# A change to a kernel

A Trainium2 kernel in raw Bass. Each change is traced through the code before it is run; then its result is given, and at the end why.

## The inputs

The reference program's inputs, by name, type and shape:

~~~text
x: float32 [32, 128, 128]
ctx_1024: float32 [32, 77, 128]
L0_xattn_Wq: float32 [128, 128]
L0_xattn_bq: float32 [128]
L0_xattn_Wk: float32 [128, 128]
L0_xattn_bk: float32 [128]
L0_xattn_Wv: float32 [128, 128]
L0_xattn_bv: float32 [128]
L0_xattn_Wo: float32 [128, 128]
L0_xattn_bo: float32 [128]
L0_ffn_Wg: float32 [8, 128]
L0_ffn_W1: float32 [8, 256, 128]
L0_ffn_b1: float32 [8, 256]
L0_ffn_W2: float32 [8, 256, 128]
L0_ffn_b2: float32 [8, 256]
L0_ffn_W3: float32 [8, 128, 256]
L0_ffn_b3: float32 [8, 128]
L1_xattn_Wq: float32 [128, 128]
L1_xattn_bq: float32 [128]
L1_xattn_Wk: float32 [128, 128]
L1_xattn_bk: float32 [128]
L1_xattn_Wv: float32 [128, 128]
L1_xattn_bv: float32 [128]
L1_xattn_Wp: float32 [128, 128]
L1_xattn_bp: float32 [128]
L1_ffn_rW: float32 [128, 8]
L1_ffn_rb: float32 [8]
L1_ffn_W1: float32 [8, 128, 512]
L1_ffn_b1: float32 [8, 512]
L1_ffn_W2: float32 [8, 512, 128]
L1_ffn_b2: float32 [8, 128]
L1_ffn_sW1: float32 [2, 128, 512]
L1_ffn_sb1: float32 [2, 512]
L1_ffn_sW2: float32 [2, 512, 128]
L1_ffn_sb2: float32 [2, 128]
~~~

## The kernel

This version passes the check below. Parts that the changes do not touch are left out, as marked.

~~~python
import numpy as np
import concourse.bass as bass
from concourse import mybir
from contextlib import ExitStack
F32 = mybir.dt.float32
F32R = mybir.dt.float32r
BF16 = mybir.dt.bfloat16
F16 = mybir.dt.float16
I32 = mybir.dt.int32
ALU = mybir.AluOpType
ACT = mybir.ActivationFunctionType
AX = mybir.AxisListType
P = 128
NT = 32
NK = 77
H = 16
DH = P // H
HG = 4
NG = H // HG
E = 8
TOPK = 2
NSH = 2
NPAIR = NT * TOPK
BLK = 256
NB = (NPAIR * P + E * (BLK - 1)) // BLK
F0, F1 = 256, 512
UP = 512
# ... lines 28 to 32 left out
WSC = NSH * B1 + NSH * NC1 + NSH
WMAX = max(W0C, W1C)
NWB = 5
NXR = 8
AHEAD = NXR - 2
NYB = 4
NQ = -(-2 * NB // NYB)
ROW = P + 2
NTOK = NT * P
PITCH = NTOK + BLK
ND = NB - TOPK * NTOK // BLK
NPAD = E + ND
GT = 4
NGRP = NT // GT
CT = GT
NCH = NT // CT
NPS = CT * TOPK
HALF = H // 2
SPAN = HALF * NK
NCK = -(-SPAN // P)
VB = 2 * 6 * 32
V_STAGE = 2 * GT * VB
KVC = P + 2 * H
NC1S = NSH * (F1 // P)
SCALE = float(1.0 / np.sqrt(np.float32(DH)))
EPS = 1e-5
BIG = 3.0e38
K_ID = 0
K_TRI = K_ID + P
K_PAIR = K_TRI + P
K_SAME = K_PAIR + P
K_BD = K_SAME + P
K_H16 = K_BD + P
K_H4 = K_H16 + H
K_REV = K_H4 + HG
K_LT = K_REV + E
K_LE = K_LT + E * E
K_TILE = K_LE + E * E
K_BASE = K_TILE + NB
K_N = K_BASE + E
D_X = GT * 6 * 32
D_N = D_X + GT * P
# ... lines 75 to 92 left out
def chunk_of(b):
    return b % 3 + 2 * (b // 3)
# ... lines 95 to 103 left out
NVP = len(value_pieces())
NVA = 4
NEARLY = 3
U_LAST = NGRP - 1
SETS = ((0, 3), (3, 5), (5, NGRP))
# ... lines 109 to 121 left out
def after(eng, sem, count):
    if isinstance(count, int) and count <= 0:
        return
    eng.wait_ge(sem, count)
def live(n):
    return 0 <= n < NGRP
W_K0 = 4
W_Q0 = W_K0 + P
W_HEAD = W_Q0 + P
# ... lines 131 to 138 left out
W_N = W_R1 + E
def build(nc, a, out):
    ctx = ExitStack()
    with ctx:
        sems = {}
        def S(name):
            if name not in sems:
                sems[name] = ctx.enter_context(nc.semaphore(name))
            return sems[name]
        def sb(name, shape, dt=F32):
            return ctx.enter_context(nc.sbuf_tensor(name, shape, dt))
# ... lines 150 to 155 left out
        sb2 = sb("sb2", [P, 1])
        cst = sb("cst", [P, K_N])
        wa = sb("wa", [P, W_N])
        wq0, wk0, wv0, wo0 = (wa[:, i:i + P] for i in (W_Q0, W_K0, W_V0, W_O0))
# ... lines 160 to 168 left out
        ones_row = sb("ones_row", [1, P])
        ident = cst[:, K_ID:K_TRI]
        kvm_all = sb("kvm_all", [P, NT * KVC])
        wide = [sb(f"wide{g}", [P, 512]) for g in range(NG)]
# ... lines 173 to 244 left out
        pairs = [ctx.enter_context(nc.psum_tensor(f"pair{i}", [P, 1024], F32)) for i in range(4)]
        bank = [p[:, i * 512:(i + 1) * 512] for p in pairs for i in range(2)]
        nums = pairs[1][:].rearrange("p (t c) -> p t c", t=GT)
        xs_dram = [nc.dram_tensor(f"xs_sorted{l}", (E * PITCH + ND * BLK, ROW), F32).ap() for l in range(2)]
        y_dram = [nc.dram_tensor(f"y_tok{l}", (TOPK * NTOK + NPAD * BLK, P), F32).ap() for l in range(2)]
        block = ctx.enter_context(nc.Block())
        def vm(u, t):
            at = (GT * (u % 2) + t) * VB
            return w_all[:, at:at + VB]
        def vm_count(n):
            return 16 * (NVP * n - NVA) if n > 0 else 0
        def value_stage(u):
            at = V_STAGE + u % 2 * GT * P
            return w_all[0:NK, at:at + GT * P]
        def kvm(g):
            return kvm_all[:, g * GT * KVC:(g + 1) * GT * KVC].rearrange("p (t c) -> p t c", t=GT)
        def unit_columns(n):
            return (3, NCK - 3)[n % 2] * P
        def rdx_bank(u):
            return 7 if u == U_LAST else 6
        def proj_bank(u):
            return 5 if u == U_LAST else 6
        def kept_bank(u):
            return 5 if u == U_LAST else 6
        def logit_bank(u):
            return 7 if u == U_LAST else 6
        def rank_bank(l):
            return bank[6 + l]
        def chunk(w, c, n):
            return w[:, c * n:(c + 1) * n]
        @block.sync
        def _(sp):
            def inputs(t0, t1, name):
                sp.dma_start(x_sb[:, t0:t1, :], a["x"][t0:t1].rearrange("b s d -> s b d")).then_inc(S(name), 16)
            def row(i, n, name):
                sp.dma_start(bias[:, i, :], a[n].partition_broadcast(P)).then_inc(S(name), 16)
            def contexts(t0, t1, name):
                sp.dma_start(ctx_all[:, t0 * NK:t1 * NK].rearrange("d (t k) -> d t k", k=NK),
                             a["ctxT"][t0:t1].rearrange("t d k -> d t k")).then_inc(S(name), 16)
# ... lines 284 to 287 left out
            def values(u):
                sp.wait_ge(S("v_kept"), u + 1)
                after(sp, S("pvn_done"), GT * (u - 1))
                at = GT * (u % 2) * VB
                blocks = w_all[:, at:at + GT * VB].rearrange("p (x c) -> p x c", c=VB // 2)
                stage = value_stage(u).rearrange("k (x c) -> k x c", c=P // 2)
                for h, k0, k1, r0, col in value_pieces()[0:NVP if u else NVP - NVA]:
                    sp.dma_start(blocks[r0:r0 + k1 - k0, :, col:col + DH], stage[k0:k1, :, h * DH:(h + 1) * DH])\
                        .then_inc(S("vm_ready"), 16)
# ... lines 297 to 313 left out
                def block_weights(u):
                    after(sp, S("y_sum"), u - NWB + 1)
                    b = u - l * NB
                    e = sp.value_load(e_i[0:1, 0, b:b + 1], min_val=0, max_val=E - 1)
                    sp.dma_start(w_blk[u % NWB][:, 0:wc], wsrc[bass.ds(e, 1)].rearrange("o p c -> p (o c)"))\
                        .then_inc(S(f"w_in{u % NWB}"), 16)
# ... lines 320 to 330 left out
                def tail_rows(k):
                    r = sp.value_load(tail_i[0:1, k:k + 1], min_val=0, max_val=(E - 1) * PITCH + NTOK)
                    sp.dma_start(xs_dram[l][bass.ds(r, BLK), :], a["pads"][k]).then_inc(S("xs_padded"), 16)
# ... lines 334 to 361 left out
            def results(l, c, name, groups):
                for g in groups:
                    r = c * NTOK + g * GT * P
                    sp.dma_start(xa[:, GT * g:GT * (g + 1), c, 0:P],
                                 y_dram[l][r:r + GT * P, :].rearrange("(t p) d -> p t d", p=P))\
                        .then_inc(S(f"{name}{g}"), 16)
# ... lines 368 to 371 left out
        def _(pool):
# ... lines 373 to 384 left out
            def link(ins):
                links[0] += 1
                ins.then_inc(S("pool_link"), 1)
                pool.wait_ge(S("pool_link"), links[0])
# ... lines 389 to 413 left out
            def attention0():
# ... lines 415 to 420 left out
                def keys(u):
                    pool.wait_ge(S("kf_ready"), u + 1)
                    after(pool, S("s_done"), 2 * GT * (u - 1))
                    for t in range(GT):
                        last = g.tensor_tensor(kblk[u % 2][t].rearrange("p (h k) -> p h k", h=HG),
                                               kf4[:, t * NK:(t + 1) * NK].unsqueeze(1).to_broadcast([P, HG, NK]),
                                               cst[:, K_H4:K_REV].unsqueeze(2).to_broadcast([P, HG, NK]), ALU.mult)
                    last.then_inc(S("kblk_ready"), 1)
                for v in range(-1, NGRP):
# ... lines 430 to 441 left out
                    if v == -1:
                        g.tensor_copy(kvm_all[:].rearrange("p (t c) -> p t c", t=NT)[:, :, P + H:KVC],
                                      cst[:, K_H16:K_H4].unsqueeze(1).to_broadcast([P, NT, H])).then_inc(S("kvm_const"), 1)
                    if live(v - 3):
                        scatter(0, v - 3, 4, 6)
# ... lines 447 to 479 left out
            def rows_sorted(l):
                pool.wait_ge(S("xs_padded"), 16 * (l + 1) * E)
                pool.wait_ge(S(f"rows{l}"), TOPK * 16 * NT)
                g.memset(mark[:], 0.0).then_inc(S("sorted"), 1)
# ... lines 484 to 490 left out
        def _(act):
            s_ = nc.scalar
            def first_row(i, n):
                act.dma_start(bias[:, i, :], a[n].partition_broadcast(P)).then_inc(S("bias_in0"), 16)
            act.dma_start(wa[:, 0:W_HEAD], a["wa"][:, 0:W_HEAD]).then_inc(S("head_in"), 16)
            act.dma_start(cst[:], a["cst"]).then_inc(S("cst_in"), 16)
            act.dma_start(wa[:, W_HEAD:W_N], a["wa"][:, W_HEAD:W_N]).then_inc(S("wa_in"), 16)
            first_row(1, "bo0")
# ... lines 499 to 502 left out
            def copy_out(dst, src):
                return s_.activation(dst, src, ACT.Copy)
            def normed(w, t, dst, src):
                return s_.activation(dst, src, ACT.Identity, bias=nmr4[w][:, t:t + 1], scale=rstd4[w][:, t:t + 1])
            def keep_input(l, u):
                act.wait_ge(S("lne_norm"), NGRP * l + u + 1)
                for t in range(GT):
                    last = normed(1, t, xa[:, GT * u + t, :, 0:P],
                                  x_sb[:, GT * u + t, :].unsqueeze(1).to_broadcast([P, TOPK, P]))
                last.then_inc(S(f"xe_ready{l}"), 1)
            def norm_input(l, u, dst):
                act.wait_ge(S("ln_norm"), NGRP * l + u + 1)
                for t in range(GT):
                    last = normed(0, t, dst[:, t * P:(t + 1) * P], x_sb[:, GT * u + t, :])
                last.then_inc(S(f"xn_ready{l}"), 1)
            def tail_rows(l, k):
                act.wait_ge(S("tails"), l + 1)
                r = act.value_load(tail_i[0:1, k:k + 1], min_val=0, max_val=(E - 1) * PITCH + NTOK)
                act.dma_start(xs_dram[l][bass.ds(r, BLK), :], a["pads"][k]).then_inc(S("xs_padded"), 16)
            def context_values(g):
                act.wait_ge(S("cx_vals"), g + 1)
                copy_out(kvm(g)[0:NK, :, 0:P], bank[2 + g % 2][0:NK, :].rearrange("k (t d) -> k t d", t=GT))\
                    .then_inc(S("cx_v"), 1)
            def context_exp(g):
                act.wait_ge(S("cx_sub"), g + 1)
                s_.activation(cxk[g][0:NK, :], cxk[g][0:NK, :], ACT.Exp).then_inc(S("cx_exp"), 1)
            def attention0():
                def exps(T, gs):
                    for gr in gs:
                        G = NG * T + gr
# ... lines 533 to 538 left out
                def kept_turned(u):
                    act.wait_ge(S("xeT_done0"), u + 1)
                    copy_out(xeT0, bank[kept_bank(u)][:]).then_inc(S("xeT_ready0"), 1)
                def input_turned(u):
                    act.wait_ge(S("xnT_done0"), u + 1)
                    copy_out(xnT0, bank[7][:]).then_inc(S("xnT_ready0"), 1)
                def expanded(u):
                    act.wait_ge(S("rdx_done"), u + 1)
                    copy_out(rdx[:], bank[rdx_bank(u)][:]).then_inc(S("rdx_ready"), 1)
                def key_features(u):
                    act.wait_ge(S("k_done"), u + 1)
                    after(act, S("kblk_ready"), u)
                    s_.activation(kf4[:], bank[7][:, 0:GT * NK], ACT.Identity, bias=qk_col[:, 1:2])\
                        .then_inc(S("kf_ready"), 1)
# ... lines 553 to 558 left out
                def queries(u):
                    act.wait_ge(S("q_done0"), u + 1)
                    after(act, S("s_done"), 2 * GT * (u - 1))
                    s_.activation(qT4[u % 2][:], bank[7][:], ACT.Identity, bias=qk_col[:, 0:1])\
                        .then_inc(S("qT_ready"), 1)
# ... lines 564 to 639 left out
                def turned(done, dst, name, u):
                    act.wait_ge(S(done), u + 1)
                    copy_out(dst, bank[0][:]).then_inc(S(name), 1)
# ... lines 643 to 688 left out
        def _(dve):
            v = nc.vector
            links = [0]
            def link(ins):
                links[0] += 1
                ins.then_inc(S("route"), 1)
                dve.wait_ge(S("route"), links[0])
            def choose(l, c, k):
                ts = slice(c * CT, (c + 1) * CT)
                def over_e(ap):
                    return ap.unsqueeze(2).to_broadcast([P, CT, E])
                rev = cst[:, K_REV:K_LT].unsqueeze(1).to_broadcast([P, CT, E])
                if k == 0:
                    after(dve, S("delta"), NCH * l + c)
                    src = lg[:, ts, :]
                else:
                    src = lg2[:]
                    link(v.scalar_tensor_tensor(src, oh[:, ts, 0, :], -BIG, lg[:, ts, :], ALU.mult, ALU.add))
                link(v.reduce_max(top[:, k, :], src, AX.X))
                link(v.tensor_tensor(eqs[:], src, over_e(top[:, k, :]), ALU.is_equal))
                link(v.tensor_tensor(eqs[:], eqs[:], rev, ALU.mult))
                link(v.reduce_max(first[:, k, :], eqs[:], AX.X))
                link(v.tensor_tensor(oh[:, ts, k, :], rev, over_e(first[:, k, :]), ALU.is_equal))
                if k == 1:
                    after(dve, S("gexp"), NCH * l + c - 1)
                    link(v.tensor_tensor(delta[c % 2][:], top[:, 1, :], top[:, 0, :], ALU.subtract))
                    link(v.tensor_tensor(top[:, 0, :], first[:, 0, :], first[:, 1, :], ALU.is_lt))
                    v.tensor_scalar(high_[c % 2][:], top[:, 0, :], float(NTOK), None, ALU.mult).then_inc(S("delta"), 1)
            def sums(l, c):
                n = NPS * E
                dve.wait_ge(S("colsum"), NCH * l + c + 1)
                v.tensor_copy(csum[0:n, c, :], rank_bank(l)[0:n, 0:1].to_broadcast([n, P])).then_inc(S("csum"), 1)
            def slots(l, c):
                ct = CT
                n = NPS
                ts = slice(c * ct, (c + 1) * ct)
                ex = exd[c % 2][:, 0:ct]
                after(dve, S("slots"), NCH * l + c)
                dve.wait_ge(S("gexp"), NCH * l + c + 1)
                link(v.tensor_scalar(wsum[:, 0:ct], ex, 1.0, None, ALU.add))
                link(v.reciprocal(gate[0][:, ts], wsum[:, 0:ct]))
                link(v.tensor_tensor(gate[1][:, ts], ex, gate[0][:, ts], ALU.mult))
                dve.wait_ge(S("ranks"), NCH * l + c + 1)
                for i, (g0, g1) in enumerate(SETS[:-1]):
                    if g1 == c:
                        link(v.tensor_copy(pre[:, i:i + 1], rank_bank(l)[0:1, E - 1:E]))
                link(v.tensor_tensor(posn[:, 0:n, :], rank_bank(l)[:, 0:n * E].rearrange("p (c e) -> p c e", e=E),
                                     cst[:, K_BASE:K_N].unsqueeze(1).to_broadcast([P, n, E]), ALU.add))
                link(v.tensor_tensor(posn[:, 0:n, :], posn[:, 0:n, :], oh[:, ts, :, :].rearrange("p t c e -> p (t c) e"),
                                     ALU.mult))
                link(v.reduce_sum(slot[:, 0:n], posn[:, 0:n, :], AX.X))
                v.tensor_copy(slot_i[:, c * n:(c + 1) * n], slot[:, 0:n]).then_inc(S("slots"), 1)
            def region_tails(l):
                dve.wait_ge(S("counts"), l + 1)
                link(v.tensor_tensor(tail[:], bank[4 - l][0:1, 0:E], cst[0:1, K_BASE:K_N], ALU.add))
                v.tensor_copy(tail_i[:], tail[:]).then_inc(S("tails"), 1)
            def block_list(l):
                link(v.tensor_scalar(cnt[:], bank[4 - l][:, 0:E], float(BLK - 1), None, ALU.add))
                link(v.tensor_copy(cnt_i[:], cnt[:]))
                link(v.tensor_single_scalar(til_i[:], cnt_i[:], 8, ALU.arith_shift_right))
                link(v.tensor_copy(til[:], til_i[:]))
                tb = til[:].unsqueeze(1).to_broadcast([P, E, E])
                link(v.tensor_tensor(tmp64[:, 0], tb, cst[:, K_LE:K_LE + E * E].rearrange("p (a b) -> p a b", a=E),
                                     ALU.mult))
                link(v.reduce_sum(t_end[:], tmp64[:, 0], AX.X))
                link(v.tensor_tensor(tiles[:], cst[0:1, K_TILE:K_TILE + NB], t_end[0:1, E - 1:E].to_broadcast([1, NB]),
                                     ALU.add))
                link(v.tensor_tensor(ecmp[:], t_end[0:1, :].unsqueeze(1).to_broadcast([1, NB, E]),
                                     tiles[:].unsqueeze(2).to_broadcast([1, NB, E]), ALU.is_le))
                link(v.reduce_sum(erow[:, 0, :], ecmp[:], AX.X))
                link(v.tensor_tensor(ecmp[:], ecmp[:], til[0:1, :].unsqueeze(1).to_broadcast([1, NB, E]), ALU.mult))
                link(v.reduce_sum(eblk[:], ecmp[:], AX.X))
                link(v.tensor_tensor(eblk[:], tiles[:], eblk[:], ALU.subtract))
                link(v.tensor_scalar(eblk[:], eblk[:], float(BLK), None, ALU.mult))
                link(v.tensor_scalar(pad_b[:], tiles[:], 0.0, None, ALU.is_lt))
                link(v.tensor_scalar(erow[:, 1, :], erow[:, 0, :], float(PITCH), None, ALU.mult))
                link(v.tensor_tensor(erow[:, 1, :], erow[:, 1, :], eblk[:], ALU.add))
                link(v.scalar_tensor_tensor(erow[:, 1, :], pad_b[:], float(E * PITCH + ND * BLK), erow[:, 1, :],
                                            ALU.mult, ALU.add))
                link(v.tensor_scalar(erow[:, 2, :], pad_b[:], -1.0, float(l + 2), ALU.mult, ALU.add))
                v.tensor_copy(e_i[:], erow[:]).then_inc(S("emap"), 1)
                at = l * NB
                n = len(SETS)
                below = ecmp[:].rearrange("p b e -> p (b e)")[:, 0:n * NYB * NQ].rearrange("p (i u) -> p i u", i=n)
                last = t_end[0:1, E - 2:E - 1]
                link(v.tensor_scalar(pre[:], pre[:], float(BLK - 1), None, ALU.add))
                link(v.tensor_copy(pre_i[:], pre[:]))
                link(v.tensor_single_scalar(pre_i[:], pre_i[:], 8, ALU.arith_shift_right))
                link(v.tensor_copy(until[:, 0:1], last))
                link(v.tensor_copy(until[:, 1:n], pre_i[:]))
                link(v.tensor_tensor(until[:, 1:n], until[:, 1:n], last.to_broadcast([1, n - 1]), ALU.add))
                link(v.memset(below, 0.0))
                if l == 1:
                    link(v.memset(below[:, :, 0:NB], 1.0))
                link(v.tensor_tensor(below[:, :, at:at + NB], tiles[:].unsqueeze(1).to_broadcast([1, n, NB]),
                                     until[:].unsqueeze(2).to_broadcast([1, n, NB]), ALU.is_lt))
                link(v.reduce_sum(low[:].rearrange("p (i k) -> p i k", i=n),
                                  below.rearrange("p i (j k) -> p i k j", k=NYB), AX.X))
                link(v.tensor_scalar(low[:], low[:], float(2 * 16), None, ALU.mult))
                v.tensor_copy(low_i[:], low[:]).then_inc(S("low_set"), 1)
# ... lines 789 to 791 left out
                def copy_x(u):
                    dve.wait_ge(S("xT_done"), u + 1)
                    after(dve, S("up_done"), 2 * (u - 1))
                    v.tensor_copy(xT[u % 2][:], bank[6][:, 0:BLK]).then_inc(S("xT_ready"), 1)
# ... lines 796 to 809 left out
                                    w_blk[u % NWB][:, ycol:ycol + P].unsqueeze(1).to_broadcast([P, 2, P]), ALU.add)\
                        .then_inc(S("y_sum"), 1)
                    dve.wait_ge(S("y_sum"), u + 1)
                    v.tensor_tensor(y[:], y[:], xr[u % NXR][:, :, P + 1:P + 2].to_broadcast([P, 2, P]), ALU.mult)\
                        .then_inc(S("y_ready"), 1)
                u0, u1 = l * NB, (l + 1) * NB
                copy_x(u0)
                for u in range(u0, u1 + 2):
                    if u + 1 < u1:
                        copy_x(u + 1)
                    if u >= u0 + 2:
                        outputs(u - 2)
                    if u < u1 and l == 0:
                        gated(u)
                    if l == 0 and u < 3 * NGRP:
                        context_soft(*divmod(u, 3))
            def shared_add(g):
                dve.wait_ge(S("sT_done"), g + 1)
                xg = x_sb[:, GT * g:GT * (g + 1), :].rearrange("p t d -> p (t d)")
                v.tensor_tensor(xg, xg, bank[7][:], ALU.add).then_inc(S("sx_added"), 1)
            def combine(l, g, c, done):
                dve.wait_ge(S(("low_in", "high_in")[c] + str(g)), 16 * (l + 1))
                xg = x_sb[:, GT * g:GT * (g + 1), :]
                v.tensor_tensor(xg, xg, xa[:, GT * g:GT * (g + 1), c, 0:P], ALU.add).then_inc(S(done), 1)
            def moments(l, w, name, u):
                for t in range(GT):
                    last = v.bn_stats(bns[w][:, t, :], x_sb[:, GT * u + t, :])
                link(last)
                if name == "ln" and l == 0:
                    after(dve, S("ln_norm"), u)
                for t in range(GT):
                    last = v.bn_aggr(mv4[w][:, t, :], bns[w][:, t, :])
                last.then_inc(S(f"{name}_var"), 1)
            def heads(ap):
                return ap.rearrange("p (h d) -> p h d", d=DH)
            def context_shift(g):
                k = heads(bank[g % 2][0:NK, :])
                dve.wait_ge(S("cx_keys"), g + 1)
                after(dve, S("cx_sub"), g)
                link(v.reduce_max(cxm[0:NK, 0, :], k, AX.X))
                v.tensor_tensor(heads(cxk[g][0:NK, :]), k, cxm[0:NK, 0, :].unsqueeze(2).to_broadcast([NK, GT * H, DH]),
                                ALU.subtract).then_inc(S("cx_sub"), 1)
            def context_soft(g, step):
                cx = heads(cxk[g][0:NK, :])
                if step == 0:
                    dve.wait_ge(S("cx_exp"), g + 1)
                    after(dve, S("cx_soft"), g)
                    link(v.reduce_sum(cxm[0:NK, 1, :], cx, AX.X))
                if step == 1:
                    link(v.reciprocal(cxm[0:NK, 2, :], cxm[0:NK, 1, :]))
                if step == 2:
                    v.tensor_tensor(cx, cx, cxm[0:NK, 2, :].unsqueeze(2).to_broadcast([NK, GT * H, DH]), ALU.mult)\
                        .then_inc(S("cx_soft"), 1)
            def context_kept(g):
                got = pairs[2 + g % 2][:].rearrange("p (b c) -> p b c", b=2)[:, :, 0:2 * (P + 1)]\
                    .rearrange("p b (t c) -> p b t c", t=2)
                kv = kvm(g).rearrange("p (b t) c -> p b t c", b=2)
                dve.wait_ge(S("kvp_done"), g + 1)
                v.tensor_tensor(kv[:, :, :, 0:P], got[:, :, :, 0:P],
                                cst[:, K_BD:K_H16].unsqueeze(1).unsqueeze(1).to_broadcast([P, 2, 2, P]), ALU.mult)
                v.tensor_tensor(kv[:, :, :, P:P + H],
                                cst[:, K_H16:K_H4].unsqueeze(1).unsqueeze(1).to_broadcast([P, 2, 2, H]),
                                got[:, :, :, P:P + 1].to_broadcast([P, 2, 2, H]), ALU.mult).then_inc(S("kvm_ready"), 1)
            def attention0():
                def score(ab):
                    return pairs[0][:].rearrange("q (b c) -> q b c", b=2)[:, :, 0:HG * NK]\
                        .rearrange("q b (h k) -> q b h k", h=HG)
                def score_max(T, ab):
                    dve.wait_ge(S("s_done"), 2 * T + ab + 1)
                    link(v.reduce_max(smax[ab][:].rearrange("q (b h) -> q b h", b=2), score(ab), AX.X))
                def score_sub(T, ab):
                    after(dve, S("t_done"), NG * (T - 1) + 2 * ab + 2)
                    v.tensor_tensor(sm[ab][:, 0:SPAN].rearrange("q (b h k) -> q b h k", b=2, k=NK), score(ab),
                                    smax[ab][:].rearrange("q (b h) -> q b h", b=2).unsqueeze(3)
                                    .to_broadcast([P, 2, HG, NK]), ALU.subtract).then_inc(S("s_sub"), 1)
                def tiles(u):
                    return x_sb[:, GT * u:GT * (u + 1), :]
                def inverse_sums(u):
                    dve.wait_ge(S("pvd_done"), GT * (u + 1))
                    v.reciprocal(rden[:], bank[5][:, 0:P]).then_inc(S("rden"), 1)
                def logits(u):
                    dve.wait_ge(S("logit_done0"), u + 1)
                    v.tensor_copy(lg[:, GT * u:GT * (u + 1), :], bank[logit_bank(u)][:, 0:GT * E].rearrange("p (t e) -> p t e", e=E))\
                        .then_inc(S("lg_ready0"), 1)
                    dve.wait_ge(S("lg_ready0"), u + 1)
                def output(u):
                    dve.wait_ge(S("rdx_ready"), u + 1)
                    dve.wait_ge(S("pvn_done"), GT * (u + 1))
                    v.tensor_tensor(oT0, bank[4][:], rdx[:], ALU.mult).then_inc(S("o_ready0"), 1)
                def residual(u):
                    dve.wait_ge(S("proj_done0"), u + 1)
                    dve.wait_ge(S("x_bias0"), u + 1)
                    v.tensor_tensor(tiles(u), tiles(u), bank[proj_bank(u)][:].rearrange("p (t d) -> p t d", t=GT), ALU.add)\
                        .then_inc(S("x_added0"), 1)
                    dve.wait_ge(S("x_added0"), u + 1)
                def first_window(v_, s):
                    if s == 0 and live(v_ - 3):
                        slots(0, v_ - 3)
                    if s == 1 and live(v_ - 2):
                        logits(v_ - 2)
                    if s == 2 and live(v_ - 2):
                        choose(0, v_ - 2, 0)
                    if s == 3 and live(v_ - 1):
                        residual(v_ - 1)
                def second_window(v_, s):
                    if s == 0 and live(v_ - 1):
                        inverse_sums(v_ - 1)
                    if s == 1 and live(v_ - 1):
                        output(v_ - 1)
                    if s == 2 and live(v_ - 2):
                        choose(0, v_ - 2, 1)
                    if s == 3 and live(v_ - 2):
                        sums(0, v_ - 2)
                    if s == 3 and live(v_ - 1):
                        moments(0, 1, "lne", v_ - 1)
                    if s == (3 if v_ < 0 else 1) and live(v_ + 2):
                        dve.wait_ge(S(f"x_in{min(v_ + 2, NEARLY)}"), 16)
                        moments(0, 0, "ln", v_ + 2)
                dve.wait_ge(S("x_in0"), 16)
                moments(0, 0, "ln", 0)
                dve.wait_ge(S("cst_in"), 16)
                v.memset(ones_b[:], 1.0).then_inc(S("dve_const"), 1)
                v.tensor_copy(tri[:], cst[:, K_TRI:K_PAIR]).then_inc(S("dve_const"), 1)
                v.tensor_copy(pairm[:], cst[:, K_PAIR:K_SAME]).then_inc(S("dve_const"), 1)
                v.tensor_copy(same[:], cst[:, K_SAME:K_BD]).then_inc(S("dve_const"), 1)
                dve.wait_ge(S("head_in"), 16)
                v.tensor_copy(rden[:], qk_col[:, 2:3].to_broadcast([P, P])).then_inc(S("bv_wide"), 1)
                dve.wait_ge(S("kvm_const"), 1)
                for T in range(-GT, NT):
                    v_, s = divmod(T, GT)
                    if live(v_):
                        score_max(T, 0)
                        score_sub(T, 0)
                    first_window(v_, s)
                    if live(v_):
                        score_max(T, 1)
                        score_sub(T, 1)
                    second_window(v_, s)
                    if T == -2:
                        dve.wait_ge(S("bv_done"), 1)
                        dve.wait_ge(S("bias_in0"), 32)
                        v.tensor_tensor(bias[:, 0, :], bank[6][:, 0:P], bias[:, 1, :], ALU.add)\
                            .then_inc(S("bias0_ready"), 1)
                inverse_sums(U_LAST)
                slots(0, U_LAST - 2)
                output(U_LAST)
                v.tensor_copy(rden[:], qk_col[:, 3:4].to_broadcast([P, P])).then_inc(S("bv_wide"), 1)
                residual(U_LAST)
                moments(0, 1, "lne", U_LAST)
                logits(U_LAST - 1)
                choose(0, U_LAST - 1, 0)
                choose(0, U_LAST - 1, 1)
                sums(0, U_LAST - 1)
                context_shift(0)
                slots(0, U_LAST - 1)
                context_shift(1)
                logits(U_LAST)
                choose(0, U_LAST, 0)
                choose(0, U_LAST, 1)
                sums(0, U_LAST)
                region_tails(0)
                block_list(0)
                slots(0, U_LAST)
                for g in range(2, NGRP):
                    context_shift(g)
                dve.wait_ge(S("bv_done"), 2)
                dve.wait_ge(S("bias_in1"), 16 * 3)
                v.tensor_tensor(bias[:, 5, :], bank[5][:, 0:P], bias[:, 5, :], ALU.add).then_inc(S("bias1_ready"), 1)
            attention0()
            routed(0)
            def shared_bias():
                dve.wait_ge(S("ws_in"), 16)
                sbc = NSH * (B1 + NC1)
                link(v.tensor_tensor(sb2[:], w_sh[:, sbc:sbc + 1], w_sh[:, sbc + 1:sbc + 2], ALU.add))
                v.tensor_scalar(sb2[:], sb2[:], 1.0 / NSH, None, ALU.mult).then_inc(S("sb2_ready"), 1)
            def attention1():
                def over_d(ap):
                    return ap.unsqueeze(2).to_broadcast([P, GT * H, DH])
                def tiles(u):
                    return x_sb[:, GT * u:GT * (u + 1), :]
                def add_results(u):
                    combine(0, u, 0, "comb0")
                    dve.wait_ge(S("comb0"), u + 1)
                    combine(0, u, 1, "combined0")
                def with_bias(u):
                    dve.wait_ge(S("xn_ready1"), u + 1)
                    v.tensor_tensor(tiles(u), tiles(u), bias[:, 5, :].unsqueeze(1).to_broadcast([P, GT, P]), ALU.add)\
                        .then_inc(S("x_bias1"), 1)
                def query(u):
                    dve.wait_ge(S("q1_done"), u + 1)
                    link(v.tensor_tensor(qb4.rearrange("p (t d) -> p t d", t=GT),
                                         bank[1][:].rearrange("p (t d) -> p t d", t=GT),
                                         bias[:, 2, :].unsqueeze(1).to_broadcast([P, GT, P]), ALU.add))
                    link(v.reduce_max(fmax4[:], heads(qb4), AX.X))
                    v.tensor_tensor(heads(qb4), heads(qb4), over_d(fmax4[:]), ALU.subtract).then_inc(S("f_sub"), 1)
                def logits(u):
                    dve.wait_ge(S("logit_done1"), u + 1)
                    link(v.tensor_tensor(lg[:, GT * u:GT * (u + 1), :],
                                         bank[1][:, 0:GT * E].rearrange("p (t e) -> p t e", e=E),
                                         rb[:].unsqueeze(1).to_broadcast([P, GT, E]), ALU.add))
                def output(u):
                    def by_tile(ap):
                        return ap.rearrange("p (t h d) -> p t h d", t=GT, d=DH)
                    def over(a, b):
                        return frec4[:, :, a:b].unsqueeze(3).to_broadcast([P, GT, H, DH])
                    dve.wait_ge(S("num_done1"), u + 1)
                    link(v.reciprocal(frec4[:], nums[:, :, P:KVC]))
                    v.tensor_tensor(by_tile(o4), nums[:, :, 0:P].rearrange("p t (h d) -> p t h d", d=DH), over(0, H),
                                    ALU.mult)
                    link(v.tensor_tensor(by_tile(e4), by_tile(e4), over(H, 2 * H), ALU.mult))
                    v.tensor_tensor(o4, o4, e4, ALU.add).then_inc(S("o_ready1"), 1)
                def residual(u):
                    dve.wait_ge(S("proj_done1"), u + 1)
                    dve.wait_ge(S("x_bias1"), u + 1)
                    v.tensor_tensor(tiles(u), tiles(u), bank[1][:].rearrange("p (t d) -> p t d", t=GT), ALU.add)\
                        .then_inc(S("x_added1"), 1)
                    dve.wait_ge(S("x_added1"), u + 1)
                for u in range(-2, NGRP + 2):
                    if live(u):
                        with_bias(u)
                    if live(u + 1):
                        dve.wait_ge(S("combined0"), u + 2)
                        moments(1, 0, "ln", u + 1)
                    if u == -1:
                        for g in range(3, NGRP):
                            context_kept(g)
                        shared_bias()
                    if live(u):
                        query(u)
                    if live(u + 2):
                        add_results(u + 2)
                    if live(u - 3):
                        shared_add(u - 3)
                    if live(u - 1):
                        logits(u - 1)
                        choose(1, u - 1, 0)
                        choose(1, u - 1, 1)
                    if live(u):
                        output(u)
                    if live(u - 1):
                        sums(1, u - 1)
                        if u == NGRP:
                            region_tails(1)
                        slots(1, u - 1)
                    if live(u):
                        residual(u)
                        moments(1, 1, "lne", u)
                    if u == NGRP:
                        block_list(1)
                shared_add(NGRP - 1)
            for g in range(3):
                context_kept(g)
            attention1()
            routed(1)
            for g0, g1 in SETS:
                for g in range(g0, g1):
                    dve.wait_ge(S("sx_added"), g + 1)
                    combine(1, g, 0, "comb1")
                for g in range(g0, g1):
                    dve.wait_ge(S("comb1"), g + 1)
                    combine(1, g, 1, "x_final")
        @block.tensor
        def _(pe):
            mm = nc.tensor.matmul
            def one(out_, l_, r_):
                return mm(out_, l_, r_, start=True, stop=True)
            def turn(out_, in_):
                return nc.tensor.transpose(out_, in_, ident)
            oh2 = oh[:].rearrange("p t c e -> p (t c e)")
            def column_sums(l, c):
                n = NPS * E
                pe.wait_ge(S("delta"), NCH * l + c + 1)
                after(pe, S("csum"), NCH * l + c - 1)
                one(rank_bank(l)[0:n, 0:1], oh2[:, c * n:(c + 1) * n], ones_b[:]).then_inc(S("colsum"), 1)
            def ranks(l, c):
                n = NPS * E
                pe.wait_ge(S("csum"), NCH * l + c + 1)
                after(pe, S("slots"), NCH * l + c - 1)
                o_ = rank_bank(l)[:, 0:n]
                mm(o_, tri[:], oh2[:, c * n:(c + 1) * n], start=True, stop=False)
                for k in range(c):
                    mm(o_, csum[0:n, k, :], same[0:n, 0:n], start=False, stop=False)
                mm(o_, csum[0:n, c, :], pairm[0:n, 0:n], start=False, stop=True).then_inc(S("ranks"), 1)
                if c == NCH - 1:
                    for k in range(NCH):
                        last = mm(bank[4 - l][:, 0:E], csum[0:n, k, :], same[0:n, 0:E], start=(k == 0),
                                  stop=(k == NCH - 1))
                    last.then_inc(S("counts"), 1)
            def context_values(g):
                after(pe, S("cx_v"), g - 1)
                for t in range(GT):
                    at = (GT * g + t) * NK
                    last = one(bank[2 + g % 2][0:NK, t * P:(t + 1) * P], ctx_all[:, at:at + NK], wv1)
                last.then_inc(S("cx_vals"), 1)
            def context_keys(g):
                after(pe, S("cx_sub"), g - 1)
                mm(bank[g % 2][0:NK, :], ones_row[:, 0:NK], bias[0:1, 3, :].unsqueeze(1).to_broadcast([1, GT, P]),
                   start=True, stop=False)
                for t in range(GT):
                    at = (GT * g + t) * NK
                    last = mm(bank[g % 2][0:NK, t * P:(t + 1) * P], ctx_all[:, at:at + NK], wk1,
                              start=False, stop=(t == GT - 1))
                last.then_inc(S("cx_keys"), 1)
            def context_product(g):
                pe.wait_ge(S("cx_soft"), g + 1)
                after(pe, S("kvm_ready"), g - 1)
                for t in range(GT):
                    at = t // 2 * 512 + t % 2 * (P + 1)
                    last = one(pairs[2 + g % 2][:, at:at + P + 1], cxk[g][0:NK, t * P:(t + 1) * P],
                               kvm(g)[0:NK, t, 0:P + 1])
                last.then_inc(S("kvp_done"), 1)
            def attention0():
                def tile(ap, t):
                    return ap[:, t * P:(t + 1) * P]
                def turns4(b, src, name):
                    for t in range(GT):
                        last = turn(tile(bank[b], t), tile(src, t))
                    last.then_inc(S(name), 1)
                def score(T, ab):
                    u, t = divmod(T, GT)
                    if t == 0 and ab == 0:
                        pe.wait_ge(S("qT_ready"), u + 1)
                        pe.wait_ge(S("kblk_ready"), u + 1)
                    after(pe, S("s_sub"), 2 * T + ab)
                    for i in range(2):
                        r = slice(32 * (2 * ab + i), 32 * (2 * ab + i) + 32)
                        last = one(bank[i][:, 0:HG * NK], tile(qT4[u % 2], t)[r, :], kblk[u % 2][t][r, :])
                    last.then_inc(S("s_done"), 1)
                def turns(T, gs):
                    for gr in gs:
                        G = NG * T + gr
# ... lines 1141 to 1145 left out
                def weights_of(T, gr, i):
                    c = chunk_of(3 * (gr % 2) + i)
                    return tile(pT[T % 2][gr // 2 * 2 + c // 3], c % 3)
# ... lines 1149 to 1177 left out
                def logits(u):
                    pe.wait_ge(S("xeT_ready0"), u + 1)
                    for t in range(GT):
                        last = one(bank[logit_bank(u)][:, t * E:(t + 1) * E], tile(xeT0, t), wr[0])
                    last.then_inc(S("logit_done0"), 1)
                def expand(u):
# ... lines 1184 to 1186 left out
                    for t in range(GT):
                        last = one(tile(bank[rdx_bank(u)], t), dcst[:, D_X + t * P:D_X + (t + 1) * P], rden[:])
                    last.then_inc(S("rdx_done"), 1)
                def kept_turned(u):
# ... lines 1191 to 1196 left out
                def keys(u):
# ... lines 1198 to 1200 left out
                    pe.wait_ge(S(f"ctx_in{min(u, NEARLY)}"), 16)
                    one(bank[7][:, 0:GT * NK], wk0, ctx_all[:, u * GT * NK:(u + 1) * GT * NK])\
                        .then_inc(S("k_done"), 1)
                def values(u):
                    pe.wait_ge(S("kf_ready"), u + 1)
                    if u == 0:
                        pe.wait_ge(S("wa_in"), 16)
                    for t in range(GT):
                        at = (GT * u + t) * NK
                        last = one(tile(bank[7 if u else 5], t)[0:NK, :], ctx_all[:, at:at + NK], wv0)
                    last.then_inc(S("v_done"), 1)
                def input_turned(u):
# ... lines 1213 to 1218 left out
                def query(u):
                    pe.wait_ge(S("xnT_ready0"), u + 1)
                    one(bank[7][:], wq0, xnT0).then_inc(S("q_done0"), 1)
                def project(u):
                    pe.wait_ge(S("o_ready0"), u + 1)
                    for t in range(GT):
                        last = one(tile(bank[proj_bank(u)], t), tile(oT0, t), wo0)
                    last.then_inc(S("proj_done0"), 1)
                for T in range(-GT, NT):
# ... lines 1228 to 1257 left out
                    if s == 1 and live(v + 1):
                        values(v + 1)
                    if s == 2 and live(v - 1):
                        project(v - 1)
                    if s == 2 and live(v + 1):
                        query(v + 1)
                    if s == 3 and live(v - 2):
                        ranks(0, v - 2)
                    if T == -3:
                        pe.wait_ge(S("bv_wide"), 1)
                        one(bank[6][:, 0:P], rden[:], wo0).then_inc(S("bv_done"), 1)
                        pe.wait_ge(S("dve_const"), 4)
                summed(NT - 1)
                weighted(NT - 1)
                expand(U_LAST)
                pe.wait_ge(S("s_sub"), 2 * NT)
                pe.wait_ge(S("bias_in0"), 32)
                context_keys(0)
                kept_turned(U_LAST - 1)
                project(U_LAST)
                logits(U_LAST - 1)
                context_keys(1)
                context_values(0)
                context_values(1)
                column_sums(0, U_LAST - 1)
                ranks(0, U_LAST - 1)
                kept_turned(U_LAST)
                context_values(2)
                logits(U_LAST)
                context_keys(2)
                context_values(3)
                pe.wait_ge(S("slots"), U_LAST)
                column_sums(0, U_LAST)
                ranks(0, U_LAST)
                pe.wait_ge(S("bv_wide"), 2)
                one(bank[5][:, 0:P], rden[:], wp1).then_inc(S("bv_done"), 1)
                for g in range(3, NGRP):
                    context_keys(g)
                    if live(g + 1):
                        context_values(g + 1)
            def routed(l):
                nc_ = (NC0, NC1)[l]
                nu = UP // P
                u0, u1 = l * NB, (l + 1) * NB
                def h_count(u):
                    return NC0 * NB * l + nc_ * (u - u0)
                def turn_x(u):
                    pe.wait_ge(S(f"xr_in{u % NXR}"), 16 * (u // NXR + 1))
                    after(pe, S("xT_ready"), u)
                    for t in range(2):
                        last = turn(bank[6][:, t * P:(t + 1) * P], xr[u % NXR][:, t, 0:P])
                    last.then_inc(S("xT_done"), 1)
                def up(u):
                    k, w = u % 2, w_blk[u % NWB]
                    pe.wait_ge(S("xT_ready"), u + 1)
                    pe.wait_ge(S(f"w_in{u % NWB}"), 16 * (u // NWB + 1))
                    after(pe, S("h_ready"), h_count(max(u - 1, u0)))
                    for c in range(nu):
                        last = one(chunk(bank[2 * k + c // 2], c % 2, BLK), chunk(w, c, P), xT[k][:])
                        if c % 2 == 1:
                            last.then_inc(S("up_done"), 1)
                def down(u):
                    k, w = u % 2, w_blk[u % NWB]
                    after(pe, S("y_sum"), u - 1)
                    pe.wait_ge(S("h_ready"), h_count(u + 1))
                    for t in range(2):
                        for c in range(nc_):
                            last = mm(bank[4 + k][:, t * P:(t + 1) * P], hT[k][:, c, t * P:(t + 1) * P],
                                      chunk(w, nu + c, P), start=(c == 0), stop=(c == nc_ - 1))
                    last.then_inc(S("down_done"), 1)
                turn_x(u0)
                for u in range(u0, u1 + 1):
                    if u + 1 < u1:
                        turn_x(u + 1)
                    if u < u1:
                        up(u)
                    if u > u0:
                        down(u - 1)
            attention0()
            pe.wait_ge(S("emap"), 1)
            pe.wait_ge(S("bias1_ready"), 1)
            pe.wait_ge(S("cx_v"), NGRP)
            routed(0)
            pe.wait_ge(S("y_sum"), NB)
            for g in range(NGRP - 2):
                context_product(g)
            pe.wait_ge(S("ws_in"), 16)
            def attention1():
                def tile(ap, t):
                    return ap[:, t * P:(t + 1) * P]
                def half(u, k):
                    i, down = divmod(16 * (u - 1) - 8 + k, 2)
                    if not down and 0 <= i < NC1S * NGRP:
                        shared_up(i)
                    if down and 1 <= i <= NC1S * NGRP:
                        shared_down(i - 1)
                def shared_up(i):
                    g, c = divmod(i, NC1S)
                    s, c = divmod(c, NC1)
                    pe.wait_ge(S("xeT_ready1"), g + 1)
                    after(pe, S("sh_ready"), i - 1)
                    one(bank[4 + i % 2][:], w_sh[:, s * B1 + c * P:s * B1 + (c + 1) * P],
                        xeT_all[:, g * GT * P:(g + 1) * GT * P]).then_inc(S("sup_done"), 1)
                def shared_down(i):
                    g, c = divmod(i, NC1S)
                    s, k = divmod(c, NC1)
                    pe.wait_ge(S("sh_ready"), i + 1)
                    if c == 0:
                        after(pe, S("sy_ready"), g)
                    wd = s * B1 + UP + k * P
                    mm(bank[6][:], w_sh[:, wd:wd + P], hS[i % 4][:], start=(c == 0), stop=(c == NC1S - 1))\
                        .then_inc(S("sdown_step"), 1)
                def shared_turn(u):
                    pe.wait_ge(S("sy_ready"), u + 1)
                    pe.wait_ge(S("slots"), NCH + min(u + 2, NGRP))
                    after(pe, S("sx_added"), u)
                    for t in range(GT):
                        last = turn(tile(bank[7], t), tile(yS[u % 2], t))
                    last.then_inc(S("sT_done"), 1)
                def turns(src, name):
                    for t in range(GT):
                        last = turn(tile(bank[0], t), src(t))
                    last.then_inc(S(name), 1)
                def input_turned(u):
                    pe.wait_ge(S("xn_ready1"), u + 1)
                    after(pe, S("oT_ready1"), u)
                    turns(lambda t: tile(xn4, t), "xnT_done1")
                def query(u):
                    pe.wait_ge(S("xnT_ready1"), u + 1)
                    after(pe, S("x_added1"), u)
                    for t in range(GT):
                        last = one(tile(bank[1], t), tile(xnT4, t), wq1)
                    last.then_inc(S("q1_done"), 1)
                def expert_turned(u):
                    pe.wait_ge(S("xe_ready1"), u + 1)
                    turns(lambda t: xa[:, GT * u + t, 0, 0:P], "xeT_done1")
                def exps_turned(u):
                    pe.wait_ge(S("f_exp"), u + 1)
                    after(pe, S("xeT_ready1"), u)
                    turns(lambda t: tile(e4, t), "eT_done1")
                def logits(u):
                    pe.wait_ge(S("xeT_ready1"), u + 1)
                    for t in range(GT):
                        last = one(bank[1][:, t * E:(t + 1) * E], tile(xeT_all, GT * u + t), wr[1])
                    last.then_inc(S("logit_done1"), 1)
                def values(u):
                    pe.wait_ge(S("eT_ready1"), u + 1)
                    if u == 0:
                        pe.wait_ge(S("kvm_ready"), NGRP)
                    for t in range(GT):
                        last = one(nums[:, t, 0:KVC], tile(eT4, t), kvm_all[:, (GT * u + t) * KVC:(GT * u + t + 1) * KVC])
                    last.then_inc(S("num_done1"), 1)
                def out_turned(u):
                    pe.wait_ge(S("o_ready1"), u + 1)
                    turns(lambda t: tile(o4, t), "oT_done1")
                def project(u):
                    pe.wait_ge(S("oT_ready1"), u + 1)
                    for t in range(GT):
                        last = one(tile(bank[1], t), tile(oT4, t), wp1)
                    last.then_inc(S("proj_done1"), 1)
                for u in range(NGRP + 2):
                    def fill(*ks):
                        for k in ks:
                            half(u, k)
                    if live(u):
                        input_turned(u)
                    if u == 0:
                        for g in range(NGRP - 2, NGRP):
                            context_product(g)
                    fill(0, 1)
                    if live(u):
                        query(u)
                    fill(2, 3)
                    if live(u - 1):
                        expert_turned(u - 1)
                    fill(4, 5)
                    if live(u):
                        exps_turned(u)
                    if live(u - 1):
                        logits(u - 1)
                    fill(6, 7)
                    if live(u):
                        values(u)
                    fill(8, 9)
                    if live(u - 1):
                        after(pe, S("sx_added"), u - 2)
                        column_sums(1, u - 1)
                    fill(10)
                    if live(u):
                        out_turned(u)
                    fill(11)
                    if live(u - 1):
                        ranks(1, u - 1)
                    fill(12)
                    if live(u):
                        project(u)
                    if live(u - 2):
                        shared_turn(u - 2)
                    fill(13, 14, 15)
            attention1()
            pe.wait_ge(S("emap"), 2)
            routed(1)
def kernel(**inputs):
    import concourse.bacc as _bacc
    from concourse.bass_utils import run_bass_kernel_spmd as _run
    i = {k: np.asarray(v) for k, v in inputs.items()}
    A0, A1, M0, M1 = "L0_xattn_", "L1_xattn_", "L0_ffn_", "L1_ffn_"
    def cols(v):
        return v.reshape(v.shape[0], -1, P).transpose(0, 2, 1)
    def rows(v):
        return np.broadcast_to(v[:, None, :], (E, P, P))
    def halves(w):
        e, f, d = w.shape
        return w.reshape(e, f // P, P, d).transpose(0, 2, 1, 3).reshape(e, P, f // P * d)
    w0 = np.concatenate([i[M0 + "W1"].transpose(0, 2, 1), i[M0 + "W2"].transpose(0, 2, 1),
                         halves(i[M0 + "W3"].transpose(0, 2, 1)),
                         cols(i[M0 + "b1"]), cols(i[M0 + "b2"]), rows(i[M0 + "b3"])], axis=2)
    w1 = np.concatenate([i[M1 + "W1"], halves(i[M1 + "W2"]), cols(i[M1 + "b1"]), rows(i[M1 + "b2"])], axis=2)
    ws = np.concatenate([np.concatenate([i[M1 + "sW1"][s], halves(i[M1 + "sW2"])[s]], axis=1) for s in range(NSH)]
                        + [cols(i[M1 + "sb1"])[s] for s in range(NSH)]
                        + [cols(i[M1 + "sb2"])[s] for s in range(NSH)], axis=1)
    wa = np.concatenate([i[n][:, None] for n in (A0 + "bq", A0 + "bk", A0 + "bv", A1 + "bv")]
                        + [i[A0 + "Wk"].T, i[A0 + "Wq"].T, i[A0 + "Wv"].T, i[A0 + "Wo"].T, i[M0 + "Wg"].T]
                        + [i[A1 + "Wq"].T, i[A1 + "Wk"].T, i[A1 + "Wv"].T, i[A1 + "Wp"].T, i[M1 + "rW"]], axis=1)
    pp, tt, cc = np.ogrid[:P, :NT, :TOPK]
    ids = (cc * NTOK + tt * P + pp).reshape(P, -1).astype(np.int32)
    pads = np.zeros((NPAD, BLK, ROW), np.float32)
    pads[:, :, P] = (TOPK * NTOK + np.arange(NPAD * BLK, dtype=np.int32).reshape(NPAD, BLK)).view(np.float32)
    arrays = {
        "x": i["x"], "ids": ids, "pads": pads, "ctxT": i["ctx_1024"].transpose(0, 2, 1), "cst": constants(), "dcst": spread_constants(), "w0": w0, "w1": w1,
        "ws": ws,
        "wa": wa, "rb": i[M1 + "rb"], "bo0": i[A0 + "bo"], "bq1": i[A1 + "bq"], "bk1": i[A1 + "bk"], "bp1": i[A1 + "bp"],
    }
    arrays = {"in_" + k: np.ascontiguousarray(v) for k, v in arrays.items()}
    nc = _bacc.Bacc("TRN2", target_bir_lowering=False, num_devices=1)
    aps = {k[3:]: nc.dram_tensor(k, v.shape, mybir.dt.from_np(v.dtype), kind="ExternalInput").ap()
           for k, v in arrays.items()}
    out = nc.dram_tensor("out", (NT, P, P), F32, kind="ExternalOutput").ap()
    build(nc, aps, out)
    r = _run(nc, [arrays], core_ids=[0])
    return r.results[0]["out"]
~~~

## The check

Each version is built for the chip and then run in the instruction-level simulator with its race detector on. The run must end, and the outputs must be finite and agree with the reference within bounds. A version can fail by a data race, a semaphore race, a deadlock, NaN or inf, wrong values, a read of memory that it has not written, or a refusal by the build. The simulator fills memory that was never written with NaN and refuses most reads of bytes that still belong to an earlier tile.

## Change 1, to the kernel above

~~~diff
--- before.py
+++ after.py
@@ -967,10 +967,12 @@
                 choose(0, U_LAST, 0)
                 choose(0, U_LAST, 1)
                 sums(0, U_LAST)
+                context_shift(2)
                 region_tails(0)
                 block_list(0)
+                context_shift(3)
                 slots(0, U_LAST)
-                for g in range(2, NGRP):
+                for g in range(4, NGRP):
                     context_shift(g)
                 dve.wait_ge(S("bv_done"), 2)
                 dve.wait_ge(S("bias_in1"), 16 * 3)
@@ -1415,6 +1417,10 @@
                     for t in range(GT):
                         last = one(tile(bank[1], t), tile(oT4, t), wp1)
                     last.then_inc(S("proj_done1"), 1)
+                def keep_clock(n, b):
+                    for _ in range(n):
+                        one(bank[b][:], ident, cst[:, 0:512])
+                keep_clock(3, 3)
                 for u in range(NGRP + 2):
                     def fill(*ks):
                         for k in ks:
@@ -1427,6 +1433,8 @@
                     fill(0, 1)
                     if live(u):
                         query(u)
+                    if u < 2:
+                        keep_clock(2, 3)
                     fill(2, 3)
                     if live(u - 1):
                         expert_turned(u - 1)
@@ -1438,6 +1446,8 @@
                     fill(6, 7)
                     if live(u):
                         values(u)
+                    if u == 0:
+                        keep_clock(3, 5)
                     fill(8, 9)
                     if live(u - 1):
                         after(pe, S("sx_added"), u - 2)
~~~

### Trace

1. The hunks in order.
   - DVE tail of `attention0`: `context_shift(2)` moves ahead of `region_tails(0)`, and `context_shift(3)` moves between `block_list(0)` and `slots(0, U_LAST)`. The loop now starts at 4. It touches banks 0 and 1, `cxm`, `cxk[2..3]`, `cx_keys` and `cx_sub`.
   - PE `attention1`: new `keep_clock(n, b)` writes `bank[b][:]` from `ident` and `cst[:, 0:512]`. It is called as (3, 3) before the loop.
   - PE loop: (2, 3) after `query(u)` for u = 0, 1.
   - PE loop: (3, 5) after `values(0)`.

2. Are all eight shifts still run once, in order? 0, 1, 2, 3, then 4..7: eight `cx_sub` increments, in the order that `after(dve, S("cx_sub"), g)` expects.

3. Can `context_shift(2)` block DVE? It waits `cx_keys` >= 3. PE issues `context_keys(2)` after `logits(U_LAST)` and before `pe.wait_ge(S("slots"), U_LAST)`. That matmul needs `cx_sub` >= 1, given by shift 0. DVE has already passed `sums(0, 7)`, whose `colsum` >= 8 comes from a later PE instruction, so `cx_keys` is already 3.

4. Can `context_shift(3)` block DVE while PE needs `slots` = 8? PE's path to `context_keys(3)` is: `slots` >= 7 (from `slots(0, 6)`), `column_sums(0, 7)`, `ranks(0, 7)` with `csum` >= 8 and `slots` >= 6, `bv_wide` >= 2 (incremented after `output(U_LAST)`), the bank 5 matmul, then `cx_sub` >= 2 (shift 1). None needs `slots` = 8 or anything new from ACT; the `cx_v` >= 2 wait of `context_values(3)` sits before `column_sums(0, 7)`. `region_tails(0)` needs `counts`, given by `ranks(0, 7)`. No cycle appears.

5. Do the shifted reads meet an overwrite? Shift 2 reads bank 0; the next writer, `context_keys(4)`, waits `cx_sub` >= 3. Shift 3 reads bank 1; `context_keys(5)` waits `cx_sub` >= 4. Row 0 of `cxm`, the one that `context_shift` uses, is reused only within DVE, behind DVE's own `after(dve, S("cx_sub"), g)`. PE enters `routed(0)` behind `bias1_ready`, which still follows shift 7 and `slots(0, 7)`, so bank 6 and banks 0 and 1 stay protected. The allocation of `cxk` is left out, so whether `cxk[2..3]` share bytes with another buffer cannot be read here.

6. Are the `keep_clock` operands legal and written? `K_BD` is 4·128 = 512, so columns 0:512 are identity, tri, pair and same, all loaded by the single `cst` DMA. DVE waits `cst_in` before `dve_const`, and PE waits `dve_const` >= 4. The output is [128, 512] fp32, exactly one 2 KiB bank, within the one-bank limit of the Trainium skill's PSUM page.

7. Call (3, 3) before the loop: who last read bank 3? `routed(0)` writes banks 2 and 3 for odd u. NB = (8192 + 2040)//256 = 39, so the last odd block is 37. `up(u)` reuses its banks on `h_ready` for blocks before u-1, so that count covers the readers; `down(38)` waits for all 39. The readers in `gated` are left out, but this reuse rule is printed. `cx_v` >= 8 closes `context_values(7)`. The six `context_product` calls use banks 4..7 only.

8. Calls (2, 3) in the loop: can they erase `nums` (banks 2 and 3)? At u = 0 they precede `values(0)`, which writes its columns with `start=True`. At u = 1, PE has passed `out_turned(0)`, waiting `o_ready1` >= 1. DVE's `output(0)` raises that after both reads of `nums` and a `link` on the following multiply. The next values come from `values(1)`, issued later. MATMULs complete in program order, as the TensorE page states.

9. Bank 3 also holds layer 1 counts through `bank[4 - l]`, written at u = 8 by `ranks(1, 7)`. The clock calls end at u = 1.

10. Call (3, 5) at u = 0: is bank 5 live? `context_product(6)` writes banks 4 and 5 at the top of u = 0, and `context_kept(6)` reads them. `values(0)` waits `kvm_ready` >= 8, so all eight reads precede the call. For shared work, `half(0, k)` starts from -24+k, so i is negative. At u = 1, k = 8 gives `shared_up(0)` on bank 4 and k = 10 gives `shared_up(1)` on bank 5, with `start=True`, later on PE. The earlier bias read of bank 5 ended before `bias1_ready`.

11. Do the uncounted matmuls disturb a semaphore? `one` adds no increment, so every threshold keeps its meaning.

12. Weighing: no fault was found. The riskiest new access is the bank 5 write, closed by `pe.wait_ge(S("kvm_ready"), NGRP)`; next is bank 3 at u = 1, closed by the `o_ready1` wait in `out_turned(0)`. The residual doubt is the unseen placement of `cxk`. The forecast is a pass.

Verdict before the run: it passes the check (chance of passing: 90 in 100).

### Result

The version passed the check.

## Why change 1 passed

A near version failed with a data race:

~~~text
PsumBankConflict: PSUM bank conflict (core 0): PE WRITE(pair2) and the earlier DVE READ(pair2) both use PSUM bank 5, partitions 0-31, and nothing orders them: the earlier instruction is DVE instruction #761 and engine PE is only synchronized with DVE instructions through #759.
Prior Instruction I-8193 : DVE TensorTensor out=[dt.float32@kvm_all_set+2688:[[5120, 128], [160, 4], [1, 16]]] in=[dt.float32@cst_set+640:[[843, 128], [0, 2], [0, 2], [1, 16]], dt.float32@pair2_set+128:[[1024, 128], [512, 2], [129, 2], [0, 16]]] op=AluOpType.mult  update:S[kvm_ready]++1
[cut]
~~~

From that version to this one:

~~~diff
--- before.py
+++ after.py
@@ -1418,8 +1418,8 @@
                         last = one(tile(bank[1], t), tile(oT4, t), wp1)
                     last.then_inc(S("proj_done1"), 1)
-                def keep_clock(n):
+                def keep_clock(n, b):
                     for _ in range(n):
-                        one(bank[5][:], ident, cst[:, 0:512])
-                keep_clock(6)
+                        one(bank[b][:], ident, cst[:, 0:512])
+                keep_clock(3, 3)
                 for u in range(NGRP + 2):
                     def fill(*ks):
@@ -1435,5 +1435,5 @@
                         query(u)
                     if u < 2:
-                        keep_clock(2)
+                        keep_clock(2, 3)
                     fill(2, 3)
                     if live(u - 1):
@@ -1448,5 +1448,5 @@
                         values(u)
                     if u == 0:
-                        keep_clock(3)
+                        keep_clock(3, 5)
                     fill(8, 9)
                     if live(u - 1):
~~~

The easiest place to break was the first `keep_clock` call. PE has then issued `context_product(0)` to `(5)`, and the last wait, `after(pe, S("kvm_ready"), g - 1)` with g = 5, covers only four increments. `context_kept(4)` and `(5)` may still be reading banks 4 to 7.

The near version wrote `bank[5]` there with `keep_clock(6)`. In its message, output offset 2688 = 4·640 + 128 identifies the second multiply of `context_kept(4)`, DVE #761, reading pair 2. #759 is therefore likely the matching multiply of `context_kept(3)`, the fourth `kvm_ready` increment. The near version's `keep_clock(2)` at u = 0 also wrote bank 5 before PE had waited for `kvm_ready` >= 8.

This version sends both to bank 3, which `context_kept` never touches. At u = 0 `values(0)` later rewrites its `nums` columns. At u = 1 `out_turned(0)` has waited on `o_ready1`. The one remaining bank 5 call, `keep_clock(3, 5)`, follows `pe.wait_ge(S("kvm_ready"), NGRP)` in `values(0)`.

The message decides the near case. The Trainium skill's PSUM page gives the chip rule: two engines must not touch one bank and quadrant at once. Beyond a collision, the early write could erase products not yet read.

The trace in hindsight. Steps 7, 8 and 10 decided it: bank 3 lies outside the context products' banks 4 to 7, `o_ready1` covers `nums` at u = 1, and `kvm_ready` >= 8 covers bank 5. The recount agrees: NB = 10232 // 256 = 39, last odd block 37, `shared_up(1)` at u = 1, k = 10. The trace did not spell out that only four `kvm_ready` increments are awaited before the loop, the fact that makes bank 5 unsafe there. Step 7 rested partly on the left-out `gated`, and step 5 left the placement of `cxk` open. The run found no conflict in either for the simulator; it settles nothing further about the chip.

To carry over. When filler matmuls are added on PE, list for each call the bank's last readers on other engines and the highest semaphore count PE has already awaited there; the same bank can be unsafe before a wait and safe after it.
